# A change to a kernel

A Trainium2 kernel in raw Bass. Each change is traced through the code before it is run; then its result is given, and at the end why.

## The inputs

The reference program's inputs, by name, type and shape:

~~~text
x: float32 [6250, 256]
src: int32 [100000]
dst: int32 [100000]
L0_gnn_W: float32 [256, 256]
L0_gnn_bias: float32 [256]
L0_mix_Wqkv: float32 [256, 768]
L0_mix_Wproj: float32 [256, 256]
L0_mix_bproj: float32 [256]
L0_mix_ln_g: float32 [256]
L0_mix_ln_b: float32 [256]
L0_mix_Wg1: float32 [256, 64]
L0_mix_bg1: float32 [64]
L0_mix_Wg2: float32 [64, 256]
L0_mix_bg2: float32 [256]
L0_ffn_attention_mask: float32 [8, 1, 1, 512]
L0_ffn_wr: float32 [256, 1]
L0_ffn_br: float32 [1]
L0_ffn_w1: float32 [256, 1024]
L0_ffn_b1: float32 [1024]
L0_ffn_w2: float32 [1024, 256]
L0_ffn_b2: float32 [256]
~~~

## The kernel

This version passes the check below. Parts that the changes do not touch are left out, as marked.

~~~python
import itertools
import struct
from contextlib import ExitStack, contextmanager
import concourse.bass as bass
from concourse import mybir
F32 = mybir.dt.float32
BF16 = mybir.dt.bfloat16
F16 = mybir.dt.float16
I32 = mybir.dt.int32
ALU = mybir.AluOpType
ACT = mybir.ActivationFunctionType
AX = mybir.AxisListType
NODES, C, EDGES = 6250, 256, 100000
P = 125
NW = NODES // P
NPAIR = NW // 2
EP, GROUPS, LANES = 128, 4, 32
EW = EDGES // EP
SPARE = (EDGES - EP * EW) // GROUPS
EC = 800
assert EP * EW + GROUPS * SPARE == EDGES and SPARE <= LANES and EW < EC
GH = C // 4
HID = 4 * C
HC = HID // 128
KEEP = NODES // 2 - 1
EPS = 1e-5
TILE = 128
COLS = 1024
LOGF = 10
NB = 34
GROUP = 2
GEDGE = GROUP * TILE
ROUND = NB // GROUP
HOTS = 8
NOH = HOTS * GROUP
NBLK = (EDGES + GEDGE - 1) // GEDGE
NROUND = NBLK // ROUND
assert NROUND * ROUND == NBLK
PAD_ROW = NODES + 3 * NW - 1
LAG = 3
NXR = 4
DUE_MAX = 32000
LEVELS_IN_GROUP = 5
STAY_TURNED = 4
HAND = COLS // GROUPS
HCH = 200
NHIST = EC // HCH
RUN = 4
COLBITS, ROWBITS = 13, 7
NOROW, NOWIN, BASE = 127, 63, 0x20000000
EMPTY = struct.unpack("<f", struct.pack("<I", BASE | NOWIN << COLBITS + ROWBITS | NOROW << COLBITS))[0]
PART = 2 * C
NEWTON = 3
TOP = 15
NPARTS = 3
DIGIT = 3
LEVELS = (1 << DIGIT) - 1
LOW = 17
COARSE = 6
STEPS = 3, 6
SEARCH = sum(STEPS)
IDX_PARTS = ((0, 4), (4, 8), (8, 12), (12, ROUND))
NB_KT = 2
PEEK_FROM, PEEK, PEEK_LEAD = 10, 12, -15
KMAX_AT = PEEK * (NPAIR - 1 - PEEK_FROM) + 16
HELD = 24
HIST_AT = (2, 11, 20)
WSS_AT = 2
KEYS_AT = 47
FIRST_LANES = (NB + LANES - 1) // LANES
USED_LANES = (NBLK * GROUP + LANES - 1) // LANES
MAINS_FIRST = (8, 16)
LEADS = (2, 12, 17, 22, 26)
XCH = 10
NXL = NW // XCH
EARLY = 768
KT_BANK = (4, 5)
EARLY_LOG = 8
SPRAY = 112
SPILL = 4
def gps_layer(nc, x, src, dst, W, bias, Wqkv, Wproj, bproj, ln_g, ln_b, Wg1, bg1, Wg2, bg2,
              wr, br, w1, b1, w2, b2, out):
    table = nc.dram_tensor("table", (NODES, PART), F16, kind="Internal").ap()
    ctx = ExitStack()
    with ctx:
        def sb(name, shape, dt=F32):
            return ctx.enter_context(nc.sbuf_tensor(name, shape, dt))
        def sem(name):
            return ctx.enter_context(nc.semaphore(name))
        bank = [ctx.enter_context(nc.psum_tensor(f"bank{i}", [128, 512], F32)) for i in range(8)]
# ... lines 91 to 137 left out
        WT = sb("WT", [128, 2, C])
# ... lines 139 to 142 left out
        Wg1_in = sb("Wg1_in", [128, 2, GH])
# ... lines 144 to 184 left out
        row_f = lnb_wide[0:1, :, :].rearrange("p a c -> p (a c)")
        ones_b = sb("ones_b", [128, 128], BF16)
        rows_b = sb("rows_b", [65, C], BF16)
        rows_h = sb("rows_h", [65, C], BF16)
        row_part = Wg1_in[0:1, :, :].rearrange("p a c -> p (a c)").bitcast(BF16)
# ... lines 190 to 195 left out
        ctxn = lnb_wide
# ... lines 197 to 216 left out
        sel_i = spent[:, 0:NW].bitcast(I32)
        sel_m = spent[:, NW:2 * NW].bitcast(I32)
        half_k = spent[:, 2 * NW:4 * NW].rearrange("p (a w) -> p a w", a=2)
        mask = spent[:, 4 * NW:7 * NW].rearrange("p (a w) -> p a w", a=3)
        scr = spent[:, 11 * NW:(11 + LEVELS) * NW].rearrange("p (a w) -> p a w", a=LEVELS)
        csum = sb("csum", [P, LEVELS + 1], BF16)
        gsum = sb("gsum", [P, 1])
        eqsum = sb("eqsum", [P, 1])
        thr = sb("thr", [P, 2])
        want = sb("want", [P, 2])
        tmp1 = nwt[:, 0, 0:LEVELS]
        above = nwt[:, 1, 0:LEVELS + 1]
        coef = spent[:, 10 * NW:11 * NW]
        names = ("edges wload wmain const const2 wtp wev hotr hist stats normd rowsh wss wsc diag nwt bn bna bg1 kps cntp chain "
                 "counted tabs final issued outs xn tp hid main hgv gtp ghT gps gate hev split xstore "
                 "moved kT kmaxd cntd kmt kmx kmr kv ekv xnr ctxp sumcp sumtp sumtc vdone ctxn wqcp wqcd pads ranked dealt oh arrived visits freed due duerow selfused "
                 "op og pp xb xm sum xh low x1 st nt zed ge zwt ztp zT hp gelu yp yv base halves csum").split()
        s = {n: sem("s_" + n) for n in names}
        s_slot = [sem(f"s_slot{j}") for j in range(NB)]
        s_xr = [sem(f"s_xr{j}") for j in range(NXR)]
        s_hself = [sem(f"s_hself{j}") for j in range(2)]
        s_xt = [sem(f"s_xt{j}") for j in range(2)]
        s_tab = [sem(f"s_tab{j}") for j in range(NPARTS)]
        s_idx = [sem(f"s_idx{j}") for j in range(len(IDX_PARTS))]
        s_x = [sem(f"s_in{j}") for j in range(NXL)]
        def tab_landed(m, n):
            return 32 * len(range(n, m, NPARTS))
        block = ctx.enter_context(nc.Block())
        src_v, dst_v = (of[0:EP * EW].rearrange("(p j) -> p j", p=EP) for of in (src, dst))
        src_s, dst_s = (of[EP * EW:EDGES].rearrange("(p a) -> p a", a=1) for of in (src, dst))
        held = [of[:, :, :].rearrange("p a c -> p (a c)") for of in (w1_sb, w2_sb)]
# ... lines 248 to 250 left out
        def turned_x(m, ahead=1):
            n = ahead * 2 * P
            if m < HELD:
                flat = held[m // 8][:, m % 8 * 2 * P:m % 8 * 2 * P + n]
                return flat.rearrange("p (w c n) -> p w c n", w=ahead, c=2)
            return xnT[:, m:m + ahead, :, :]
# ... lines 257 to 262 left out
        def at_head(eng, first, end):
            return nc.Fori(first, end, engines=(eng.engine,), head_slot={eng.engine: 0})
        @contextmanager
        def counted(eng, name, first, end):
            count = eng.alloc_register(name)
            eng.reg_mov(count, first)
            nc.br(name + "_loop", engines=(eng.engine,))
            with nc.body(name + "_loop", valid_engines=(eng.engine,)):
                q = eng.snap(count, min_val=0, max_val=NBLK - 1)
                eng.reg_add(count, count, 1)
                yield q, count
                eng.br_lt(count, end, on_true=name + "_loop", on_false=name + "_end")
            nc.switch_bb(name + "_end")
        @block.sync
        def _(sp):
# ... lines 278 to 280 left out
            for lo, hi in ((0, SPRAY), (SPRAY, EP)):
                sp.dma_start(col_of[lo:hi, 0:EW], dst_v[lo:hi, :]).then_inc(s["edges"], 16)
            sp.wait_ge(s["pads"], 2)
            for to, of in ((e_int, src_s), (col_of, dst_s)):
                sp.dma_start(to[0:EP:EP // (GROUPS * SPARE), EW:EW + 1], of).then_inc(s["edges"], 16)
# ... lines 286 to 302 left out
            for n in range(HELD // 8):
                sp.dma_start(big_t[:, n * 8:(n + 1) * 8, 0:2 * P],
                             held[n][:, 0:8 * 2 * P].rearrange("p (w c) -> p w c", w=8)).then_inc(s["moved"], 16)
            sp.wait_ge(s["moved"], 16 * (HELD // 8))
            sp.wait_ge(s["kT"], HELD // 2)
            sp.dma_start(w1_sb[:, :, :], w1.rearrange("(c p) n -> p c n", p=128)).then_inc(s["wload"], 16)
            sp.dma_start(w2_sb[:, :, :], w2.rearrange("(c p) n -> p c n", p=128)).then_inc(s["wload"], 16)
            sp.wait_ge(s["ranked"], 1)
            for c, lo, hi in hands:
                to = (lo + c * LANES) % EP
                sp.dma_start(dealt_keys[to:to + hi - lo, c * HAND:(c + 1) * HAND],
                             ranked_keys[lo:hi, c * HAND:(c + 1) * HAND]).then_inc(s["dealt"], 16)
            def table_rows(m):
                n = m % NPARTS
                sp.wait_ge(s["split"], m + 1)
                for lo, hi in row_parts:
                    sp.dma_start(tab_v[lo:hi, m, :], parts[lo:hi, n, :, :].rearrange("p a c -> p (a c)")).then_inc(s_tab[n], 16)
# ... lines 320 to 322 left out
            sp.sem_inc(s["freed"], ROUND - LAG)
            def indices(i, part):
                lo, hi = IDX_PARTS[part]
                sp.dma_start(idx_stage[:, lo * GROUP:hi * GROUP],
                             col_of[:, bass.ds(i * NB + lo * GROUP, (hi - lo) * GROUP)]).then_inc(s_idx[part], 16)
            def landed(i, k):
                for j in range(k * GROUP, (k + 1) * GROUP):
                    sp.wait_ge(s_slot[j], i * 16 + 16)
                sp.sem_inc(s["arrived"], 1)
                due = sp.value_load(due_row[0:1, bass.ds(i * ROUND + k, 1)], min_val=1, max_val=DUE_MAX)
                sp.wait_ge(s["visits"], due)
                sp.sem_inc(s["freed"], 1)
            for part in range(len(IDX_PARTS)):
                indices(0, part)
            sp.wait_ge(s["due"], 1)
            sp.wait_ge(s["gate"], NW)
            sp.dma_start(due_row[0:1, :].rearrange("a (i k) -> a i k", k=ROUND), visits_due[0:NROUND, :]).then_inc(s["duerow"], 16)
            sp.wait_ge(s["tabs"], 2)
            sp.wait_ge(s["duerow"], 16)
            with at_head(nc.sync, 0, NROUND - 1) as i:
                for part, (lo, hi) in enumerate(IDX_PARTS):
# ... lines 344 to 353 left out
        def _(g):
# ... lines 355 to 361 left out
            g.affine_select(out=ident[:, :], in_=ident[:, :], compare_op=ALU.not_equal, fill=1.0, base=0,
                            pattern=[[-1, 128]], channel_multiplier=1).then_inc(s["const2"], 1)
            g.affine_select(out=lower[:, :], in_=ones[:, 0:128], compare_op=ALU.is_gt, fill=0.0, base=0,
                            pattern=[[1, 128]], channel_multiplier=-1).then_inc(s["const2"], 1)
            g.affine_select(out=heads[:, :], in_=ones[:, 0:128], compare_op=ALU.is_ge, fill=0.0, base=0,
                            pattern=[[-32, 4], [0, 32]], channel_multiplier=1).then_inc(s["const2"], 1)
            g.wait_ge(s["const2"], 3)
            g.affine_select(out=heads[:, :], in_=heads[:, :], compare_op=ALU.is_ge, fill=0.0, base=31,
                            pattern=[[32, 4], [0, 32]], channel_multiplier=-1).then_inc(s["const2"], 1)
            g.tensor_copy(ident_b[:, :], ident[:, :]).then_inc(s["const2"], 1)
            g.wait_ge(s["const2"], 5)
            g.wait_ge(s["wsc"], 1)
            for o in range(2):
                g.tensor_scalar(diag[:, o, :], ident[:, :], wun[:, o:o + 1], None, ALU.mult).then_inc(s["diag"], 1)
                g.tensor_scalar(diag[:, 2 + o, :], ident[:, :], b_col[:, o:o + 1], None, ALU.mult).then_inc(s["diag"], 1)
            for m in range(NW):
                j, n = m % 2, m % NPARTS
                g.wait_ge(s["hev"], m + 1)
                g.tensor_tensor(parts[:, n, 1, :], h_s[:, j, :], parts[:, n, 0, :], ALU.subtract).then_inc(s["split"], 1)
            for n in range(NPARTS):
                g.wait_ge(s_tab[n], tab_landed(NW, n))
            g.wait_ge(s["tabs"], 1)
            with at_head(nc.gpsimd, 0, NROUND) as i:
                for part, (lo, hi) in enumerate(IDX_PARTS):
                    g.wait_ge(s_idx[part], i * 16 + 16)
                    for k in range(lo, hi):
                        if k == ROUND - 6 // GROUP:
                            g.wait_ge(s["vdone"], 1)
                        g.wait_ge(s["freed"], i * ROUND + (k + 1))
                        g.sem_inc(s["issued"], 1)
                        for j in range(k * GROUP, (k + 1) * GROUP):
                            g.indirect_dma_start(
                                out=gath[:, j, :], out_offset=None, in_=table[:, :],
# ... lines 395 to 397 left out
        def _(a):
# ... lines 399 to 414 left out
            def unused(of):
                return of[:, :, :].rearrange("p a c -> p (a c)").bitcast(BF16).rearrange("p (a c) -> p a c", a=SPILL)
# ... lines 417 to 434 left out
            for c in range(2):
                a.activation(Wg1_g[:, c, :], Wg1_in[:, c, :], ACT.Identity, scale=lng[:, c:c + 1]).then_inc(s["wev"], 1)
            a.wait_ge(s["wtp"], 1)
            a.activation(WT[:, :, :], bank[0][:, :].rearrange("p (c n) -> p c n", c=2), ACT.Copy).then_inc(s["wev"], 1)
            a.activation(WqT[:, :, :], bank[1][:, :].rearrange("p (c n) -> p c n", c=2), ACT.Copy).then_inc(s["wev"], 1)
            a.wait_ge(s["stats"], 1)
            def scaled(m):
                if m >= 2:
                    a.wait_ge(s["tp"], m - 1)
                a.activation(xn[:, m % 2, :], big_g[0:P, m, :], ACT.Identity, bias=nmr[:, m:m + 1],
                             scale=rstd[:, m:m + 1]).then_inc(s["xn"], 1)
            def stored(m):
                a.wait_ge(s["tp"], m + 1)
                if m == HELD:
                    a.wait_ge(s["hist"], NHIST + 1)
                a.activation(turned_x(m)[:, 0, :, :], bank[m % 2][:, 0:2 * P].rearrange("p (c n) -> p c n", c=2),
                             ACT.Copy).then_inc(s["xstore"], 1)
            def hidden_out(m):
                j = m % 2
                a.wait_ge(s["hid"], m + 1)
                a.activation(hg[:, j, :], bank[2][0:P, 0:GH], ACT.Identity,
                             scale=r2[:, m:m + 1]).then_inc(s["hgv"], 1)
            def activated(m):
                a.wait_ge(s["gtp"], m + 1)
                a.activation(hgT[0:GH, m % 2, :], bank[7][0:GH, 0:P], ACT.Gelu, bias=bg1_t[:, :]).then_inc(s["ghT"], 1)
            def gate_out(m):
                a.wait_ge(s["gps"], m + 1)
                a.activation(big_g[:, m, 0:2 * P], bank[6][:, 0:2 * P], ACT.Tanh, scale=0.5).then_inc(s["gate"], 1)
# ... lines 463 to 465 left out
            a.wait_ge(s["bg1"], 1)
            a.wait_ge(s["stats"], 2)
            for m in range(NW):
                if m + 1 < NW:
# ... lines 470 to 479 left out
            def h_out(m):
                j = m % 2
                n = m % NPARTS
                a.wait_ge(s["main"], m + 1)
                if m >= 2:
                    a.wait_ge(s["split"], m - 1)
                if m >= NPARTS:
                    a.wait_ge(s_tab[n], tab_landed(m, n))
                a.activation(h_s[:, j, :], bank[j][0:P, 0:C], ACT.Identity, scale=norm[:, m:m + 1])
                a.activation(parts[:, n, 0, :], bank[j][0:P, 0:C], ACT.Identity,
                             scale=norm[:, m:m + 1]).then_inc(s["hev"], 1)
            def exponents(m):
                j = m % 2
                a.wait_ge(s_xr[m % NXR], m // NXR * 16 + 16)
                if m >= 2:
                    a.wait_ge(s["ctxp"], m - 1)
                a.activation(x_n[:, j, 0:C], x_raw[:, m % NXR, :], ACT.Identity, bias=nmr[:, m:m + 1],
                             scale=rstd[:, m:m + 1]).then_inc(s["xnr"], 1)
                a.wait_ge(s["kv"], m + 1)
                a.activation(ek[:, j, :], bank[4 + j][0:P, 0:C], ACT.Exp).then_inc(s["ekv"], 1)
            def x_rows(m):
                if m >= NXR:
                    a.wait_ge(s["xnr"], m - NXR + 1)
                a.dma_start(x_raw[:, m % NXR, :], x_v[:, m, :]).then_inc(s_xr[m % NXR], 16)
            a.wait_ge(s["hotr"], NHIST)
# ... lines 505 to 507 left out
            for n in range(0, MAINS_FIRST[0]):
                h_out(n)
            a.wait_ge(s["kmt"], 1)
            a.activation(row_f[:, :], bank[3][0:1, C:2 * C], ACT.Copy, scale=-1.0).then_inc(s["kmx"], 1)
            a.activation(table_of[:, :], zeros[0:P, 0:1], ACT.Exp)
            for n in range(*MAINS_FIRST):
                h_out(n)
            for m in range(NW):
# ... lines 516 to 518 left out
                for n in range(MAINS_FIRST[1] + 2 * m, MAINS_FIRST[1] + 2 * m + 2):
                    if n < NW:
                        h_out(n)
            a.wait_ge(s["ctxp"], NW)
            for half in range(2):
                a.activation(key_sums[:, half, :], bank[6 + half][:, 0:C], ACT.Copy).then_inc(s["sumcp"], 1)
            a.wait_ge(s["sumtp"], 1)
            a.activation(key_sums_t[:, :, :], bank[4][:, :].rearrange("p (c n) -> p c n", c=2), ACT.Copy).then_inc(s["sumtc"], 1)
            for n in range(NPARTS):
                a.wait_ge(s_tab[n], tab_landed(NW, n))
            def loads(m, j):
                a.wait_ge(s["selfused"], m + 1)
                a.dma_start(hself[:, j, :], tab_v[:, bass.ds(m, 1), :].rearrange("p a c -> p (a c)")).then_inc(s_hself[j], 16)
                a.wait_ge(s["xm"], m + 1)
                a.dma_start(xt[:, j, :], x_v[:, bass.ds(m, 1), :].rearrange("p a c -> p (a c)")).then_inc(s_xt[j], 16)
            def hidden(m):
                a.wait_ge(s["ztp"], m + 2)
                a.activation(zT[:, :, :], bank[4][:, 0:2 * P].rearrange("p (c n) -> p c n", c=2),
                             ACT.Copy).then_inc(s["zT"], 1)
                for k in range(HC):
                    if k % 4 == 0:
                        a.wait_ge(s["hp"], m * 2 + (k // 4 + 1))
                        a.wait_ge(s["yp"], m + 1)
                    a.activation(hid[:, k, :], bank[5 + k // 4][:, (k % 4) * P:(k % 4 + 1) * P], ACT.Gelu_apprx_tanh,
                                 bias=b1_sb[:, k:k + 1]).then_inc(s["gelu"], 1)
            def window(w, j, first=False, last=False):
                if not last:
                    loads(w + 1, 1 - j)
                a.wait_ge(s["sum"], w + 1)
                a.wait_ge(s["x1"], w + 1)
                a.activation(low[:, :], bank[0][0:P, C:2 * C], ACT.Identity, scale=norm[:, bass.ds(w, 1)]).then_inc(s["low"], 1)
                if not first:
                    hidden(w - 1)
# ... lines 552 to 564 left out
        def _(t):
# ... lines 566 to 569 left out
            def histogram(n):
                t.wait_ge(s["hotr"], n + 1)
                for u in range(HCH):
                    last = t.matmul(bank[3][:, 0:NW], hot_row[:, u // RUN, :, u % RUN], hot_win[:, u // RUN, :, u % RUN],
                                    start=False, stop=False, skip_group_check=True)
                last.then_inc(s["hist"], 1)
# ... lines 576 to 595 left out
            def turn(m):
                t.wait_ge(s["xn"], m + 1)
                if m >= 2:
                    t.wait_ge(s["xstore"], m - 1)
                for c in range(2):
                    last = t.transpose(bank[m % 2][:, c * P:(c + 1) * P], xn[:, m % 2, c * 128:(c + 1) * 128], ident[0:P, 0:P])
                last.then_inc(s["tp"], 1)
            def hidden(m):
                t.wait_ge(s["xstore"], m + 1)
                if m:
                    t.wait_ge(s["hgv"], m)
                for c in range(2):
                    last = t.matmul(bank[2][0:P, 0:GH], turned_x(m)[:, 0, c, :], Wg1_g[:, c, :],
                                    start=c == 0, stop=c == 1)
                last.then_inc(s["hid"], 1)
            def keys(i):
                if i >= NB_KT:
                    t.wait_ge(s["kmaxd"], i - NB_KT + 1)
                for half in range(2):
                    for c in range(2):
                        last = t.matmul(bank[KT_BANK[i % NB_KT]][:, half * 2 * P:(half + 1) * 2 * P].rearrange("p (w n) -> p w n", w=2),
                                        qkv[:, c, C + half * 128:C + (half + 1) * 128], turned_x(2 * i, 2)[:, :, c, :],
                                        start=c == 0, stop=c == 1)
                last.then_inc(s["kT"], 1)
            def turn_gate(m):
                t.wait_ge(s["hgv"], m + 1)
                if m:
                    t.wait_ge(s["ghT"], m)
                t.transpose(bank[7][0:GH, 0:P], hg[:, m % 2, :], ident[0:P, 0:P]).then_inc(s["gtp"], 1)
            def gate(m):
                t.wait_ge(s["ghT"], m + 1)
                if m:
                    t.wait_ge(s["gate"], m)
                for half in range(2):
                    last = t.matmul(bank[6][:, half * P:(half + 1) * P], Wg2_b[:, half * 128:(half + 1) * 128], hgT[:, m % 2, :],
                                    start=True, stop=True)
                last.then_inc(s["gps"], 1)
# ... lines 633 to 650 left out
            def main(m):
                j = m % 2
                if m >= 2:
                    t.wait_ge(s["hev"], m - 1)
                for c in range(2):
                    t.matmul(bank[j][0:P, 0:C], xnT[:, m, c, :], WT[:, c, :], start=c == 0, stop=False)
                t.matmul(bank[j][0:P, 0:C], ones_b[0:65, 0:P], rows_h[:, :], start=False, stop=True).then_inc(s["main"], 1)
            def keys_of(m):
                j = m % 2
                if m >= 2:
                    t.wait_ge(s["ekv"], m - 1)
                for c in range(2):
                    t.matmul(bank[4 + j][0:P, 0:C], xnT[:, m, c, :], qkv[:, c, C:2 * C], start=c == 0, stop=False)
                t.matmul(bank[4 + j][0:P, 0:C], ones_b[0:65, 0:P], rows_b[:, :], start=False, stop=True).then_inc(s["kv"], 1)
            def contexts(m):
                j = m % 2
                t.wait_ge(s["xnr"], m + 1)
                t.wait_ge(s["ekv"], m + 1)
                for half in range(2):
                    last = t.matmul(bank[6 + half][:, 0:C + 1], ek[:, j, half * 128:(half + 1) * 128], x_n[:, j, 0:C + 1],
                                    start=m == 0, stop=m == NW - 1, skip_group_check=True)
                last.then_inc(s["ctxp"], 1)
            t.wait_ge(s["xstore"], NW)
            t.wait_ge(s["moved"], 16 * (HELD // 8))
            t.wait_ge(s["rowsh"], 1)
            for n in range(0, MAINS_FIRST[0]):
                main(n)
            t.wait_ge(s["kmaxd"], NPAIR + 1)
            for half in range(2):
                last = t.transpose(bank[3][0:1, C + half * 128:C + (half + 1) * 128], kmax[:, half:half + 1], ident[:, :])
            last.then_inc(s["kmt"], 1)
            t.wait_ge(s["gate"], NW)
            for n in range(*MAINS_FIRST):
                main(n)
            t.wait_ge(s["kmr"], 1)
            for m in range(NW):
                if m == KEYS_AT:
# ... lines 688 to 696 left out
            contexts(NW - 1)
            t.wait_ge(s["sumcp"], 2)
            for c in range(2):
                for half in range(2):
                    last = t.transpose(bank[4][:, c * C + half * 128:c * C + (half + 1) * 128],
                                       key_sums[:, half, c * 128:(c + 1) * 128], ident[:, :])
            last.then_inc(s["sumtp"], 1)
            t.wait_ge(s["sumtc"], 1)
            for half in range(2):
                for c in range(2):
                    last = t.matmul(bank[5][:, half * 128:(half + 1) * 128], key_sums_t[:, c, half * 128:(half + 1) * 128],
                                    qkv[:, c, 2 * C + half * 128:2 * C + (half + 1) * 128], start=c == 0, stop=c == 1)
            last.then_inc(s["vdone"], 1)
            loops = itertools.count()
            def sums(w, j, nth):
# ... lines 712 to 718 left out
                with counted(t, f"sums{next(loops)}", first, end) as (q, upto):
                    made = q + before
                    for value in (made, q % ROUND, made % HOTS):
                        t.compute_val(value)
                    t.wait_ge(s["arrived"], upto)
                    slots, hot_slots = bass.ds(q % ROUND, 1), bass.ds(made % HOTS, 1)
                    for u in range(GROUP):
# ... lines 726 to 729 left out
                        if u == 0:
                            last.wait_op(s["oh"], t.lower_val(made), "sem-ge")
                    last.then_inc(s["visits"], 1)
                t.matmul(bank[0][:, 0:8], ident_b[:, :], zeros_b[:, 0:8],
                         start=False, stop=True, skip_group_check=True).then_inc(s["sum"], 1)
            def attention(m):
                t.wait_ge(s["og"], m + 1)
                for half in range(2):
                    for c in range(2):
                        last = t.matmul(bank[1][:, half * P:(half + 1) * P], Wqc[:, c, half * 128:(half + 1) * 128],
                                        xnT[:, bass.ds(m, 1), c, :].rearrange("p a n -> p (a n)"), start=c == 0, stop=c == 1)
                last.then_inc(s["op"], 1)
            def project(m):
                t.wait_ge(s["og"], m + 2)
                t.wait_ge(s["xm"], m + 2)
                for c in range(2):
                    last = t.matmul(bank[3][0:P, 0:C], ogT[:, c, :], proj[:, c, :], start=c == 0, stop=c == 1)
                last.then_inc(s["pp"], 1)
            def count_marks(m):
                t.wait_ge(s["ge"], m + 1)
                return t.matmul(bank[2][0:P, 0:(1 << COARSE) - 1], ones_b[0:P, 0:P], reached[:, :],
                                start=False, stop=False, skip_group_check=True)
            def turn_z(m, count=True):
                t.wait_ge(s["zed"], m + 1)
                t.wait_ge(s["zT"], m + 1)
                if count:
                    count_marks(m)
                for c in range(2):
                    last = t.transpose(bank[4][:, c * P:(c + 1) * P], z[:, c * 128:(c + 1) * 128], ident[0:P, 0:P])
                last.then_inc(s["ztp"], 1)
            def up(m):
                t.wait_ge(s["zT"], m + 2)
                t.wait_ge(s["gelu"], m * HC + 1)
                for k in range(HC):
                    for c in range(2):
                        last = t.matmul(bank[5 + k // 4][:, (k % 4) * P:(k % 4 + 1) * P],
                                        w1_sb[:, c, k * 128:(k + 1) * 128], zT[:, c, :], start=c == 0, stop=c == 1)
                    if k % 4 == 3:
                        last.then_inc(s["hp"], 1)
            def down(m):
                t.wait_ge(s["yv"], m + 1)
                for k in range(HC):
                    if k % 4 == 0:
                        t.wait_ge(s["gelu"], m * HC + (k + 5))
                    last = t.matmul(bank[7][0:P, 0:C], hid[:, k, :], w2_sb[:, k, :], start=k == 0, stop=k == HC - 1)
                last.then_inc(s["yp"], 1)
            def window(w, j, nth, first=False, last=False):
                if not first:
                    sums(w, j, nth)
                    turn_z(w - 1)
                if not last:
                    attention(w + 1)
                if not first:
                    up(w - 1)
                if not first:
                    down(w - 1)
                if not last:
                    project(w + 1)
            t.wait_ge(s["wload"], 16 * 8)
            t.wait_ge(s["due"], 1)
            t.wait_ge(s["hev"], NW)
            sums(0, 0, 0)
            t.wait_ge(s["ctxn"], 1)
            for c in range(2):
                for half in range(2):
                    last = t.matmul(bank[4][:, c * C + half * 128:c * C + (half + 1) * 128],
                                    WqT[:, half, c * 128:(c + 1) * 128], ctxn[:, half, :], start=True, stop=True)
            last.then_inc(s["wqcp"], 1)
            t.wait_ge(s["wqcd"], 1)
            t.matmul(bank[2][0:P, 0:(1 << COARSE) - 1], ident_b[0:P, 0:P], zeros_b[0:P, 0:(1 << COARSE) - 1],
                     start=True, stop=False, skip_group_check=True)
# ... lines 801 to 820 left out
        def _(v):
            made = [0]
            def step(ins):
                made[0] += 1
                ins.then_inc(s["chain"], 1)
                v.wait_ge(s["chain"], made[0])
            nc.vector.memset(e_int[:, EW:EC], PAD_ROW).then_inc(s["pads"], 1)
            nc.vector.memset(col_of[:, EW:EC], 0).then_inc(s["pads"], 1)
            v.wait_ge(s["const"], 6)
            step(nc.vector.memset(hgT[GH:GH + 1, :, :], 1.0))
# ... lines 831 to 856 left out
            step(nc.vector.scalar_tensor_tensor(keyA[0:EP, 0:EC], row_i, -float(NW), keyA[0:EP, 0:EC], ALU.mult, ALU.add))
            step(nc.vector.tensor_copy(win_b, keyA[0:EP, 0:EC]))
            step(nc.vector.tensor_copy(e_int, keyA[0:EP, 0:EC]))
            def histogram(n, between=()):
                if n:
                    v.wait_ge(s["hist"], n)
                wins, rows = (of[:, n * HCH:(n + 1) * HCH].rearrange("p (b j) -> p b j", j=RUN) for of in (win_b, row_b))
                for w in range(NW):
                    nc.vector.tensor_scalar(hot_win[:, :, w, :], wins, float(w), None, ALU.is_equal)
                for r in range(P):
                    for at, aside in between:
                        if at == r:
                            aside()
                    last = nc.vector.tensor_scalar(hot_row[:, :, r, :], rows, float(r), None, ALU.is_equal)
                last.then_inc(s["hotr"], 1)
            def split_row(rows, made_of, ready):
                v.wait_ge(s[made_of], ready)
                for k in range(3):
                    step(nc.vector.tensor_copy(rows[32 * k:32 * k + 1, :], row_f[:, :]))
                    if k < 2:
                        step(nc.vector.tensor_copy(row_part[:, :], row_f[:, :]))
                        step(nc.vector.tensor_tensor(row_f[:, :], row_f[:, :], row_part[:, :], ALU.subtract))
            def inverse_sqrt(to, of, t):
                step(nc.vector.tensor_scalar(t.bitcast(I32), of.bitcast(I32), 1, None, ALU.logical_shift_right))
                step(nc.vector.tensor_scalar(to.bitcast(I32), t.bitcast(I32), -1.0, float(0x5F3759DF), ALU.mult, ALU.add))
                for _ in range(NEWTON):
                    step(nc.vector.tensor_tensor(t, to, to, ALU.mult))
                    step(nc.vector.tensor_tensor(t, t, of, ALU.mult))
                    step(nc.vector.tensor_scalar(t, t, -0.5, 1.5, ALU.mult, ALU.add))
                    step(nc.vector.tensor_tensor(to, to, t, ALU.mult))
            step(nc.vector.memset(hot_row[:, :, P:128, :], 0.0))
            histogram(0)
            step(nc.vector.memset(keyA[:, :], EMPTY))
            step(nc.vector.tensor_scalar(e_int, e_int, COLBITS + ROWBITS, BASE, ALU.logical_shift_left, ALU.bitwise_or))
            step(nc.vector.tensor_scalar(row_i, row_i, COLBITS, None, ALU.logical_shift_left))
            step(nc.vector.tensor_tensor(e_int, e_int, row_i, ALU.bitwise_or))
            step(nc.vector.tensor_tensor(keyA[0:EP, 0:EC].bitcast(I32), e_int, col_of[0:EP, 0:EC], ALU.bitwise_or))
            cur = [keyA, keyB]
            stages = [0]
            peeks = [0]
            def peek():
                n = peeks[0]
                v.wait_ge(s["kT"], n + 1)
                nc.vector.tensor_reduce(kpart[:, n, :], bank[KT_BANK[n % NB_KT]][:, 0:4 * P].rearrange("p (h n) -> p h n", h=2),
                                        AX.X, ALU.max).then_inc(s["kmaxd"], 1)
                peeks[0] += 1
            def exchange(lo_in, hi_in, lo_out, hi_out, quarters=4, open_keys=True):
                nc.vector.tensor_tensor(lo_out, lo_in, hi_in, ALU.min).then_inc(s["chain"], 1)
                nc.vector.tensor_tensor(hi_out, lo_in, hi_in, ALU.max).then_inc(s["chain"], 1)
                made[0] += 2
                v.wait_ge(s["chain"], made[0])
                cur.reverse()
                if open_keys:
                    before = stages[0]
                    stages[0] += quarters
                    if peeks[0] < NPAIR and stages[0] >= PEEK * (peeks[0] - PEEK_FROM) - PEEK_LEAD:
                        peek()
                        if peeks[0] == NPAIR:
                            v.wait_ge(s["kmaxd"], NPAIR)
                            nc.vector.tensor_reduce(kmax[:, :], kpart[:, :, :].rearrange("p i h -> p h i"), AX.X,
                                                    ALU.max).then_inc(s["kmaxd"], 1)
                    if before < KMAX_AT <= stages[0]:
                        split_row(rows_b, "kmx", 1)
                        v.sem_inc(s["kmr"], 1)
            def distance(d):
                a, b = (k[:, :].rearrange("p (n two d) -> p n two d", two=2, d=d) for k in cur)
                exchange(a[:, :, 0, :], a[:, :, 1, :], b[:, :, 0, :], b[:, :, 1, :])
            def swap_blocks():
                step(nc.vector.transpose(cur[1][:, :], cur[0][:, :]))
                cur.reverse()
            def turn_lanes(m):
                lanes = cur[0][:, :].rearrange("p (n l) -> p n l", l=min(2 << m, LANES))[:, :, (1 << m) // 2:min(3 << m, 2 * LANES) // 2]
                step(nc.vector.tensor_scalar(lanes, lanes, -1.0, None, ALU.mult))
            def local_stage(k, e, lo, hi, open_keys=True):
                size = 1 << k
                a, b = (q[:, lo:hi] for q in cur)
                if e == k - 1:
                    a, b = (q.rearrange("p (n s) -> p n s", s=size) for q in (a, b))
                    back = a[:, :, size - 1:size // 2 - 1:-1] if size > 2 else a[:, :, 1:2]
                    exchange(a[:, :, 0:size // 2], back, b[:, :, 0:size // 2], b[:, :, size // 2:size],
                             (hi - lo) // 256, open_keys)
                else:
                    a, b = (q.rearrange("p (n two d) -> p n two d", two=2, d=1 << e) for q in (a, b))
                    exchange(a[:, :, 0, :], a[:, :, 1, :], b[:, :, 0, :], b[:, :, 1, :], (hi - lo) // 256, open_keys)
# ... lines 941 to 943 left out
            def lead(lo, hi):
                for k, e in early[lo:hi]:
                    local_stage(k, e, 0, EARLY, open_keys=False)
# ... lines 947 to 961 left out
            def statistics():
                v.wait_ge(s["kps"], 1)
                nc.vector.tensor_tensor(bg1_t[:, :], bank[6][0:GH, 0:1], bg1_t[:, :], ALU.add).then_inc(s["bg1"], 1)
                v.wait_ge(s["wtp"], 1)
                step(nc.vector.tensor_copy(unscale[:, :], bank[2][0:P, 0:C]))
                step(nc.vector.tensor_copy(row_f[:, :], bank[2][0:1, C:2 * C]))
# ... lines 968 to 972 left out
                v.sem_inc(s["stats"], 1)
# ... lines 974 to 977 left out
                v.sem_inc(s["stats"], 1)
# ... lines 979 to 1002 left out
                local_stage(k, e, 0, COLS)
            a, b = cur
            by_four = a[:, :].rearrange("p (r h two) -> p h two r", h=2, two=2)
            by_hand = b[:, :].rearrange("p (h two r) -> p h two r", h=2, two=2)
            exchange(by_four[:, :, 0, :], by_four[:, :, 1, :], by_hand[:, :, 0, :], by_hand[:, :, 1, :])
            assert cur[0] is ranked_keys and cur[1] is dealt_keys
            v.sem_inc(s["ranked"], 1)
            step(nc.vector.tensor_copy(dealt_keys[:, 0:HAND], ranked_keys[:, 0:HAND]))
            v.wait_ge(s["hist"], NHIST + 1)
            nc.vector.tensor_copy(deg[:, :], bank[3][0:P, 0:NW]).then_inc(s["nwt"], 1)
            v.wait_ge(s["nwt"], 1)
            step(nc.vector.tensor_scalar(nwt[:, 0, :], deg[:, :], 1.0, None, ALU.add))
            inverse_sqrt(norm[:, :], nwt[:, 0, :], nwt[:, 1, :])
            v.sem_inc(s["normd"], 1)
            peek()
            split_row(rows_h, "wtp", 1)
            v.sem_inc(s["rowsh"], 1)
            peek()
            v.wait_ge(s["dealt"], 16 * len(hands))
            cur.reverse()
            for k, e in upper:
                local_stage(k, e, 0, COLS)
            for m in range(1, LEVELS_IN_GROUP + 1):
                if m <= STAY_TURNED:
                    swap_blocks()
                turn_lanes(m)
                for e in range(m - 1, -1, -1):
                    distance(1 << e)
                if m < STAY_TURNED:
                    swap_blocks()
                for e in range(LOGF - 1, (4 if m >= STAY_TURNED else -1), -1):
                    distance(1 << e)
            assert peeks[0] == NPAIR and stages[0] > KMAX_AT
            assert cur[0] is tile_keys
            other = cur[1]
            keys_t = tile_keys[:, :].bitcast(I32).rearrange("q (f l) -> q l f", l=LANES)
            col_t = col_of[:, :].rearrange("q (l f) -> q l f", f=LANES)
            other_t = other[:, :].bitcast(I32).rearrange("q (l f) -> q l f", f=LANES)
            for lo, hi in ((0, FIRST_LANES), (FIRST_LANES, USED_LANES)):
                nc.vector.tensor_scalar(col_t[:, lo:hi, :], keys_t[:, lo:hi, :], (1 << COLBITS) - 1, None,
                                        ALU.bitwise_and).then_inc(s["tabs"], 1)
            step(nc.vector.tensor_scalar(other_t[:, 0:USED_LANES, :], keys_t[:, 0:USED_LANES, :], COLBITS,
                                         (1 << ROWBITS + 6) - 1, ALU.logical_shift_right, ALU.bitwise_and))
            nc.vector.tensor_copy(row_of[:, 0:USED_LANES * LANES],
                                  other[:, 0:USED_LANES * LANES].bitcast(I32)).then_inc(s["tabs"], 1)
            v.wait_ge(s["tabs"], 3)
            step(nc.vector.transpose(other[:, :], tile_keys[:, :]))
            ends_of = tile_keys[:, 904:904 + 2 * LANES].rearrange("p (a f) -> p a f", a=2)
# ... lines 1051 to 1093 left out
            nc.vector.scalar_tensor_tensor(visits_due[0:LANES, :], sums_due, float(1 + HOTS), block_no[0:LANES, :],
                                           ALU.add, ALU.add).then_inc(s["due"], 1)
            v.wait_ge(s["due"], 1)
            for n in ("x1", "og", "yv"):
                v.sem_inc(s[n], 1)
            v.sem_inc(s["xm"], 2)
            v.wait_ge(s["xnr"], NW)
            loops = itertools.count()
            def bounds_of(m):
                return (v.value_load(first_block[0:1, bass.ds(m, 1)], min_val=0, max_val=NBLK - 1),
                        v.value_load(end_block[0:1, bass.ds(m, 1)], min_val=1, max_val=NBLK),
                        v.value_load(made_row[0:1, bass.ds(m, 1)], min_val=1, max_val=DUE_MAX))
            def hots(m, bounds):
                first, end, before = bounds
                row_base = minus_row[:, bass.ds(m, 1)]
                with counted(v, f"hots{next(loops)}", first, end) as (q, upto):
                    made = q + before
                    for value in (made, made % HOTS, q * GROUP):
                        v.compute_val(value)
                    v.wait_ge(s["visits"], made)
                    slots = bass.ds(made % HOTS, 1)
                    for u in range(GROUP):
                        last = nc.vector.tensor_scalar(
                            onehot_g[:, slots, u * 128:(u + 1) * 128].rearrange("p a r -> p (a r)"),
                            iota_b[:, :], row_of[:, bass.ds(q * GROUP + u, 1)], row_base,
                            ALU.subtract, ALU.is_equal)
                    last.then_inc(s["oh"], 1)
            def base_of(m):
                return big_g[0:P, bass.ds(m, 1), :].rearrange("p a c -> p (a c)")
            def gated(m):
                v.wait_ge(s["op"], m + 2)
                v.wait_ge(s["pp"], m + 1)
                nc.vector.scalar_tensor_tensor(ogT[:, :, :], big_g[:, bass.ds(m, 1), 0:2 * P].rearrange("p a (c n) -> p (a c) n", c=2),
                                               1.0, bank[1][:, 0:2 * P].rearrange("p (c n) -> p c n", c=2),
                                               ALU.add, ALU.mult).then_inc(s["og"], 1)
            def mixed(m, j, nth):
                v.wait_ge(s_xt[j], nth * 16 + 16)
                nc.vector.tensor_tensor(xb[:, :], xt[:, j, :], bproj_bc[:, :], ALU.add).then_inc(s["xb"], 1)
                v.wait_ge(s["xb"], m + 1)
                v.wait_ge(s["pp"], m + 2)
                nc.vector.tensor_tensor(xm[:, :], bank[3][0:P, 0:C], xb[:, :], ALU.add).then_inc(s["xm"], 1)
            def normed(w):
# ... lines 1136 to 1165 left out
                v.wait_ge(s["ztp"], w + 1)
                nc.vector.tensor_scalar(z[:, :], x1[:, :], mv2[:, 0:1], root, ALU.subtract, ALU.mult).then_inc(s["zed"], 1)
                v.wait_ge(s["zed"], w + 1)
                nc.vector.tensor_tensor_reduce(out=zw[:, :], in0=z[:, :], in1=wr_bc[:, :], scale=1.0, scalar=0.0,
# ... lines 1170 to 1175 left out
            def fed(m):
                v.wait_ge(s["yp"], m + 2)
                nc.vector.tensor_tensor(y_all[:, bass.ds(m, 1), :].rearrange("p a c -> p (a c)"), bank[7][0:P, 0:C],
                                        b2_bc[:, :], ALU.add).then_inc(s["yv"], 1)
            def window(w, j, nth, first=False, last=False):
                bounds = None if last else bounds_of(w + 1)
                normed(w)
                if not last:
                    gated(w + 1)
                    hots(w + 1, bounds)
                if not first and not last:
                    fed(w - 1)
                if not last:
                    mixed(w + 1, 1 - j, nth)
            hots(0, bounds_of(0))
            v.wait_ge(s["wload"], 16 * 8)
            v.wait_ge(s["vdone"], 1)
            for half in range(2):
                step(nc.vector.reciprocal(rden[:, half:half + 1], bank[6 + half][:, C:C + 1]))
            for half in range(2):
                last = nc.vector.scalar_tensor_tensor(ctxn[:, half, :], bank[5][:, half * 128:(half + 1) * 128], rden[:, half:half + 1],
                                                      heads[:, :], ALU.mult, ALU.mult)
                if half == 0:
                    step(last)
            last.then_inc(s["ctxn"], 1)
            v.wait_ge(s["wqcp"], 1)
            nc.vector.tensor_scalar(Wqc[:, :, :], bank[4][:, :].rearrange("p (c n) -> p c n", c=2), 0.5, None,
                                    ALU.mult).then_inc(s["wqcd"], 1)
            gated(0)
            mixed(0, 0, 0)
            v.wait_ge(s["wqcd"], 1)
            marks_i, high = marks.bitcast(I32), reached_i
            step(nc.vector.tensor_copy(marks_i, iota_f[0:P, 1:1 << COARSE]))
# ... lines 1209 to 1224 left out
            def low_part():
                step(nc.vector.tensor_scalar(sel_i[:, :], sel_m[:, :], (1 << LOW) - 1, None, ALU.bitwise_and))
                nc.vector.tensor_copy(half_k[:, 1, :], sel_i[:, :]).then_inc(s["halves"], 1)
            def last_but_one():
                fed(NW - 2)
# ... lines 1230 to 1236 left out
            def raised(part, bit):
                step(nc.vector.scalar_tensor_tensor(thr[:, part:part + 1], above[:, LEVELS:LEVELS + 1], float(1 << bit),
                                                    thr[:, part:part + 1], ALU.mult, ALU.add))
# ... lines 1240 to 1290 left out
_INS = ["x", "src", "dst", "L0_gnn_W", "L0_gnn_bias", "L0_mix_Wqkv", "L0_mix_Wproj", "L0_mix_bproj", "L0_mix_ln_g",
        "L0_mix_ln_b", "L0_mix_Wg1", "L0_mix_bg1", "L0_mix_Wg2", "L0_mix_bg2", "L0_ffn_wr", "L0_ffn_br",
        "L0_ffn_w1", "L0_ffn_b1", "L0_ffn_w2", "L0_ffn_b2"]
def kernel(**inputs):
# ... lines 1295 to 1300 left out
    for name in _INS:
        a = _np.ascontiguousarray(inputs[name])
        arrays[f"in_{name}"] = a
        args.append(nc.dram_tensor(f"in_{name}", a.shape, _mybir.dt.from_np(a.dtype), kind="ExternalInput").ap())
    args.append(nc.dram_tensor("out_0", (NODES, C), _mybir.dt.float32, kind="ExternalOutput").ap())
# ... lines 1306 to 1309 left out
~~~

## The check

Each version is built for the chip and then run in the instruction-level simulator with its race detector on. The run must end, and the outputs must be finite and agree with the reference within bounds. A version can fail by a data race, a semaphore race, a deadlock, NaN or inf, wrong values, a read of memory that it has not written, or a refusal by the build. The simulator fills memory that was never written with NaN and refuses most reads of bytes that still belong to an earlier tile.

## Change 1, to the kernel above

~~~diff
--- before.py
+++ after.py
@@ -62,7 +62,6 @@
 IDX_PARTS = ((0, 4), (4, 8), (8, 12), (12, ROUND))
 NB_KT = 2
 PEEK_FROM, PEEK, PEEK_LEAD = 10, 12, -15
-KMAX_AT = PEEK * (NPAIR - 1 - PEEK_FROM) + 16
 HELD = 24
 HIST_AT = (2, 11, 20)
 WSS_AT = 2
@@ -229,7 +228,7 @@
         coef = spent[:, 10 * NW:11 * NW]
         names = ("edges wload wmain const const2 wtp wev hotr hist stats normd rowsh wss wsc diag nwt bn bna bg1 kps cntp chain "
                  "counted tabs final issued outs xn tp hid main hgv gtp ghT gps gate hev split xstore "
-                 "moved kT kmaxd cntd kmt kmx kmr kv ekv xnr ctxp sumcp sumtp sumtc vdone ctxn wqcp wqcd pads ranked dealt oh arrived visits freed due duerow selfused "
+                 "moved kT kmaxd cntd kmt kmx kmr kv ekv xnr ctxp sumcp sumtp sumtc vdone ctxn wqcp wqcd pads ranked dealt rowstep oh arrived visits freed due duerow selfused "
                  "op og pp xb xm sum xh low x1 st nt zed ge zwt ztp zT hp gelu yp yv base halves csum").split()
         s = {n: sem("s_" + n) for n in names}
         s_slot = [sem(f"s_slot{j}") for j in range(NB)]
@@ -374,8 +373,27 @@
             for o in range(2):
                 g.tensor_scalar(diag[:, o, :], ident[:, :], wun[:, o:o + 1], None, ALU.mult).then_inc(s["diag"], 1)
                 g.tensor_scalar(diag[:, 2 + o, :], ident[:, :], b_col[:, o:o + 1], None, ALU.mult).then_inc(s["diag"], 1)
+            rowsteps = [0]
+            def row_step(ins):
+                rowsteps[0] += 1
+                ins.then_inc(s["rowstep"], 1)
+                g.wait_ge(s["rowstep"], rowsteps[0])
+            def split_row(rows):
+                for k in range(3):
+                    row_step(g.tensor_copy(rows[32 * k:32 * k + 1, :], row_f[:, :]))
+                    if k < 2:
+                        row_step(g.tensor_copy(row_part[:, :], row_f[:, :]))
+                        row_step(g.tensor_tensor(row_f[:, :], row_f[:, :], row_part[:, :], ALU.subtract))
+            g.wait_ge(s["stats"], 1)
+            g.wait_ge(s["wev"], 4)
+            split_row(rows_h)
+            g.sem_inc(s["rowsh"], 1)
             for m in range(NW):
                 j, n = m % 2, m % NPARTS
+                if m == MAINS_FIRST[0]:
+                    g.wait_ge(s["kmx"], 1)
+                    split_row(rows_b)
+                    g.sem_inc(s["kmr"], 1)
                 g.wait_ge(s["hev"], m + 1)
                 g.tensor_tensor(parts[:, n, 1, :], h_s[:, j, :], parts[:, n, 0, :], ALU.subtract).then_inc(s["split"], 1)
             for n in range(NPARTS):
@@ -869,13 +887,6 @@
                             aside()
                     last = nc.vector.tensor_scalar(hot_row[:, :, r, :], rows, float(r), None, ALU.is_equal)
                 last.then_inc(s["hotr"], 1)
-            def split_row(rows, made_of, ready):
-                v.wait_ge(s[made_of], ready)
-                for k in range(3):
-                    step(nc.vector.tensor_copy(rows[32 * k:32 * k + 1, :], row_f[:, :]))
-                    if k < 2:
-                        step(nc.vector.tensor_copy(row_part[:, :], row_f[:, :]))
-                        step(nc.vector.tensor_tensor(row_f[:, :], row_f[:, :], row_part[:, :], ALU.subtract))
             def inverse_sqrt(to, of, t):
                 step(nc.vector.tensor_scalar(t.bitcast(I32), of.bitcast(I32), 1, None, ALU.logical_shift_right))
                 step(nc.vector.tensor_scalar(to.bitcast(I32), t.bitcast(I32), -1.0, float(0x5F3759DF), ALU.mult, ALU.add))
@@ -907,7 +918,6 @@
                 v.wait_ge(s["chain"], made[0])
                 cur.reverse()
                 if open_keys:
-                    before = stages[0]
                     stages[0] += quarters
                     if peeks[0] < NPAIR and stages[0] >= PEEK * (peeks[0] - PEEK_FROM) - PEEK_LEAD:
                         peek()
@@ -915,9 +925,6 @@
                             v.wait_ge(s["kmaxd"], NPAIR)
                             nc.vector.tensor_reduce(kmax[:, :], kpart[:, :, :].rearrange("p i h -> p h i"), AX.X,
                                                     ALU.max).then_inc(s["kmaxd"], 1)
-                    if before < KMAX_AT <= stages[0]:
-                        split_row(rows_b, "kmx", 1)
-                        v.sem_inc(s["kmr"], 1)
             def distance(d):
                 a, b = (k[:, :].rearrange("p (n two d) -> p n two d", two=2, d=d) for k in cur)
                 exchange(a[:, :, 0, :], a[:, :, 1, :], b[:, :, 0, :], b[:, :, 1, :])
@@ -1015,8 +1022,6 @@
             inverse_sqrt(norm[:, :], nwt[:, 0, :], nwt[:, 1, :])
             v.sem_inc(s["normd"], 1)
             peek()
-            split_row(rows_h, "wtp", 1)
-            v.sem_inc(s["rowsh"], 1)
             peek()
             v.wait_ge(s["dealt"], 16 * len(hands))
             cur.reverse()
@@ -1032,7 +1037,7 @@
                     swap_blocks()
                 for e in range(LOGF - 1, (4 if m >= STAY_TURNED else -1), -1):
                     distance(1 << e)
-            assert peeks[0] == NPAIR and stages[0] > KMAX_AT
+            assert peeks[0] == NPAIR
             assert cur[0] is tile_keys
             other = cur[1]
             keys_t = tile_keys[:, :].bitcast(I32).rearrange("q (f l) -> q l f", l=LANES)
~~~

### Trace

1. The diff, in order:
 - The constant `KMAX_AT` goes.
 - Semaphore `rowstep` is added.
 - The GpSimd block gains `row_step`, its own `split_row`, a `rows_h` split before its m loop (waits `stats`>=1 and `wev`>=4, raises `rowsh`), and a `rows_b` split at m == 8 (waits `kmx`, raises `kmr`).
 - The Vector block loses `split_row`, both calls, both increments, the `before` bookkeeping and half of an assert.
 - Buffers: `row_f` (partition 0 of `lnb_wide`), `row_part` (partition 0 of `Wg1_in` as bf16), `rows_h`, `rows_b`. No bank or shape changes.

2. Names. `before` and `KMAX_AT` have no remaining printed use. `before` in `hots` comes from `bounds`. `rowstep` is in `names`, so `s["rowstep"]` exists. The GpSimd `split_row(rows)` takes one argument and both calls give one. The names resolve.

3. Operands. `row_f` is [1, 256] F32. `row_part` is 2*64 = 128 fp32 viewed as 256 bf16. `rows[32*k:32*k+1, :]` is [1, 256] bf16 at partitions 0, 32, 64. All are SBUF, so GpSimd's lack of a PSUM port does not bite; the PSUM row is still moved by Vector in `statistics` or by ACT at `kmx`. The subtract mixes F32 and BF16; the `parts` subtract on the same engine already mixes `h_s` with F16 `parts`. Copies start at partition 0 and land at 32 or 64: each is a single dim-0 run. The Trainium skill does not say whether a Pool copy may shift start partition; its remark that each core serves its own 16 partitions leaves a small doubt.

4. Same-engine order. The Trainium skill's GPSIMD Engine Reference warns that consecutive Pool instructions are no barrier between cores. A split has 3 + 2*2 = 7 instructions. Trip k=0: copy to row 0, value 1; copy to `row_part`, 2; subtract, 3. Trip k=1 ends at 6, k=2 at 7. Each `row_step` attaches the increment to the instruction and waits for that exact total. The second split runs 8 to 14. Only this queue raises `rowstep`, and one instruction is pending per wait, so no other increment can meet a wait. `g.sem_inc(s["rowsh"], 1)` and the `kmr` increment come after the waits on 7 and 14, hence after landed data.

5. Is `row_f` ready at `stats`>=1? `statistics` runs `step(nc.vector.tensor_copy(row_f[:, :], bank[2][0:1, C:2 * C]))`, and `step` waits on completion. `v.sem_inc(s["stats"], 1)` follows. Lines 968 to 972 and 974 to 977 are left out; nothing printed rewrites `row_f` there. That edge covers the first read.

6. Is `Wg1_in` free to overwrite now? The split moved from after the histogram to soon after the statistics. Readers: ACT's `Wg1_g` activations, each raising `wev`, then `WT` and `WqT`, 2+1+1 = 4 printed increments. The wait of 4 therefore covers both reads, if lines 417 to 434, which are left out, hold no earlier `wev` increment. A PE use for `kps` is plausible, since its result is added to `bg1_t`; `statistics` waits `kps`>=1 before anything else, so `stats` carries that order too. Both known kinds of reader are behind the waits.

7. `rows_h` and `rows_b` need zeros on the rows not written, because `ones_b[0:65, 0:P]` contracts 65 partitions. Their fill lies in left-out lines and is unchanged; whether it precedes `stats` cannot be seen.

8. Does raising `rowsh` earlier release something too soon? PE waits `xstore`>=NW, `moved`>=48, then `rowsh`. `stored(24)` on ACT waits `hist`>=NHIST+1, so `main(0)` still follows the histogram. `main` writes banks 0 and 1, whose transposes were evacuated by `xstore`. It reads `xnT`, `WT`, `rows_h`, all ready. ACT's `h_out` also reads `norm`, made by Vector before `normd`. Formerly `rowsh` came after `normd` on Vector, so `main` carried that order; `rowsh` no longer does. The dedicated `normd` increment has no printed waiter. ACT's lines 505 to 507, just before the first `h_out`, are left out and may hold it. The printed lines do not establish a missing edge.

9. `row_f` reuse by ACT. `a.activation(row_f[:, :], bank[3][0:1, C:2 * C]...)` waits `kmt`>=1. PE issues `kmt` only after its wait on `rowsh`, which means split 1 finished reading and rewriting `row_f`. GpSimd then waits `kmx`>=1, raised by that activation. WAR and RAW are both ordered.

10. Later reuse: `ctxn = lnb_wide` is written by Vector after `vdone`. Formerly Vector's own queue preceded it. Now: GpSimd raises `kmr`, PE waits `t.wait_ge(s["kmr"], 1)` before `keys_of` and `contexts`, and only later raises `vdone`. The chain survives the engine change.

11. Deadlock at m == 8? GpSimd has then raised `split` to 8.
 - ACT needs `split`>=6 for `h_out(7)`, so it passes through `h_out(7)`; `s_tab` needs rows up to m=4, which SP sends after `split`>=5.
 - PE's `main(7)` needs `hev`>=6, available. PE then waits `kmaxd`>=26, made by Vector peeks, which wait `kT` and need neither `split` nor `kmr`.
 - `kmt` fires, ACT raises `kmx`, GpSimd splits, `kmr` rises. PE's mains 8 to 15 need `hev`>=14 at the end; ACT's `h_out(10)` needs `split`>=9, given by GpSimd after the split.
 - SP sits in `table_rows(8)` waiting `split`>=9, but `dealt` was issued before it, so Vector is not held.
 The last trip, m=49, adds nothing new. No cycle.

12. Deadlock at the front? GpSimd waits `stats` and `wev` after raising `diag` to 4, so no consumer of `diag` starves. `wev`>=4 depends on `wtp`, and Vector no longer waits on either split.

13. Vector's removed block held `wtp` and `kmx` waits. `statistics` itself waits `wtp`; no other printed Vector read depends on `kmx`. The `chain` counter is counted in Python, so fewer steps stay consistent.

14. Weighing: the riskiest new access is GpSimd's early overwrite of `row_part` in `Wg1_in`, closed by `g.wait_ge(s["wev"], 4)` with `stats`. The order after `normd` and the zero fill rest on unseen lines. A pass is the forecast.

Verdict before the run: it passes the check (chance of passing: 77 in 100).

### Result

The version passed the check. It also gave the right result on a Trainium2 chip.

## Why change 1 passed

A near version failed with a data race:

~~~text
RaceCondition: Single-core race (core 0)
WRITE(Wg1_in) without proper synchronization with prior op READ(Wg1_in) which is Activation instruction #112, but this WRITE is only synchronized with Activation instructions through #111.
Prior Instruction I-1509 : ACT Activation wait:S[s_wmain]>=144 out=[dt.float32@Wg1_g_set:[[128, 128], [1, 64]]] in=[dt.float32@Wg1_in_set:[[128, 128], [1, 64]], 0, dt.float32@lng_set:[[2, 128], [1, 1]], 0] func=ActivationFunctionType.Identity  update:S[s_wev]++1
Current Instruction I-923 :  PL TensorCopy wait:S[s_rowstep]>=1 out=[dt.bfloat16@Wg1_in_set:[[256, 1], [1, 256]]] in=[dt.float32@lnb_wide_set:[[256, 1], [1, 256]]]  update:S[s_rowstep]++1
~~~

From that version to this one:

~~~diff
--- before.py
+++ after.py
@@ -386,4 +386,5 @@
                         row_step(g.tensor_tensor(row_f[:, :], row_f[:, :], row_part[:, :], ALU.subtract))
             g.wait_ge(s["stats"], 1)
+            g.wait_ge(s["wev"], 4)
             split_row(rows_h)
             g.sem_inc(s["rowsh"], 1)
~~~

The easiest place to break was `row_part`. It is partition 0 of `Wg1_in` viewed as bf16, so the split's `row_step(g.tensor_copy(row_part[:, :], row_f[:, :]))` overwrites weights that ACT still has to read in `a.activation(Wg1_g[:, c, :], Wg1_in[:, c, :], ...)`.

The line `g.wait_ge(s["wev"], 4)` holds it. Both of those activations raise `wev`, and so do the later `WT` and `WqT` copies, so the printed increments reach 4 only after both reads are done.

The near version differs by that one line. Its message pairs the ACT read I-1509, `Wg1_in` into `Wg1_g`, which raises `s_wev`, with the Pool copy I-923, which waits `s_rowstep`>=1 and is thus the first `row_part` copy. The write was synchronized with ACT only through #111, one short of the read's #112. So `stats` alone did not bring that activation's completion to GpSimd.

The rule, from the message and the code: a write needs a wait that covers the completion of every earlier read of those bytes on another engine.

In the original kernel the `rows_h` split stood on Vector after `v.wait_ge(s["hist"], NHIST + 1)`, much later. The exact edge that covered the read there is likely in left-out lines.

The trace in hindsight. The forecast was right. Step 6 decided it, naming the `Wg1_g` reads and counting 2+1+1 = 4 on `wev`; its condition on the left-out lines 417 to 434 was a fair one, and the clean run is consistent with the count.



Step 6 put the PE reader behind `stats` by a guess from `kps`. Step 14 credited the wait "with `stats`"; the near run shows that `stats` by itself leaves the named `Wg1_g` activation, I-1509, uncovered.

The pass settles, for this run, step 7's doubt over the zero fill and step 8's over `normd`, though the lines that do it stay unseen. Step 3's doubt about a Pool copy from partition 0 to 32 or 64 is answered by the build, the simulator and the correct chip result.

To carry over. When work moves to another engine and earlier in time, list the readers of each scratch buffer that aliases other data, and check that the new engine's waits cover the completion of every such read.
